# A change to a kernel

A Trainium2 kernel in raw Bass. Each change is traced through the code before it is run; then its result is given, and at the end why.

## The inputs

From the reference program:

~~~python
kernel_name = 'mk_flamingo_gated_d1_seqx_r4_c4e83a'
~~~

The reference program's inputs, by name, type and shape:

~~~text
x: float32 [8, 512, 256]
ctx_1024: float32 [8, 512, 256]
g_xattn: float32 [1]
g_ffn: float32 [1]
L0_xattn_Wq: float32 [256, 256]
L0_xattn_Wk: float32 [256, 256]
L0_xattn_Wv: float32 [256, 256]
L0_xattn_Wo: float32 [256, 256]
L0_ffn_Wg: float32 [256, 8]
L0_ffn_bg: float32 [8]
L0_ffn_W1: float32 [8, 256, 256]
L0_ffn_b1: float32 [8, 256]
L0_ffn_W2: float32 [8, 256, 256]
L0_ffn_b2: float32 [8, 256]
~~~

## The kernel

This version passes the check below. Parts that the changes do not touch are left out, as marked.

~~~python
from contextlib import ExitStack
import concourse.bass as bass
from concourse import mybir
ALU = mybir.AluOpType
ACT = mybir.ActivationFunctionType
AX = mybir.AxisListType
F32 = mybir.dt.float32
BF16 = mybir.dt.bfloat16
I32 = mybir.dt.int32
U32 = mybir.dt.uint32
P = 128
D = 256
KC = D // P
H = 16
EPS = 1e-5
T8 = 8
E = 8
DE = D + E
RING = 8
OUT = 8
EARLY = 2 * RING
SPREAD = 16 * T8
WARM = 7
LATE = 16 * (E // 2) * 3
W1 = KC * D + KC
W1_RING = 4
CAPPED = "an expert in the table is a count of at most E entries, capped at E - 1 where the table is made"
AHEAD = 3
YL_ORDER = (0, 2, 1)
TAB_TURNS = (EARLY // W1_RING - 2, 6)
MEAN, RSTD, TOK = D + E, D + E + 1, D + E + 2
ROW = D + E + 4
C_ID, C_TRI, C_REV, C_BASE, C_TRI8 = 0, P, 2 * P, 2 * P + 8, 2 * P + 16
C_TOK = C_TRI8 + 64
C_NUM = C_TOK + 32
C_BLK = C_NUM + E * 32
C_END = C_BLK + 2
def wait(eng, sem, value):
    if isinstance(value, int) and value <= 0:
        return
    eng.wait_ge(sem, value)
def wait_apart(eng, sem, value, passed):
    if isinstance(value, int) and value <= 0:
        return
    eng.wait_ge(sem, value)
    eng.sem_inc(passed, 1)
class Steps:
    def __init__(self, eng, sem, call, per_call):
        self.eng, self.sem, self.base, self.per, self.at = eng, sem, call * per_call, per_call, 0
    def then(self, ins, passed=None):
        ins.then_inc(self.sem, 1)
        self.at += 1
        assert self.at <= self.per
        if passed is None:
            self.eng.wait_ge(self.sem, self.base + self.at)
        else:
            wait_apart(self.eng, self.sem, self.base + self.at, passed)
def flamingo_block(nc, x, x_t, ctx_t, g_x, g_f, w_kv, w_qg, w_o, wo_t, bg, w1b, w2, b2, consts, out):
    tokens = x.shape[0]
    tiles = tokens // P
    pairs = tiles // 2
    region = P + tokens
    blocks = tiles + E - 1
    last_pair = pairs - 1
    last_batch = pairs // 2 - 1
    early_tiles = 2 * (last_pair - 3)
    assert EARLY * P <= early_tiles * P - E * (P - 1)
    x_v = x.rearrange("(p j) d -> p j d", p=P)
    rows = nc.dram_tensor("routed_rows", (E * region, ROW), F32).ap()
    with ExitStack() as stack:
        def sb(name, shape, dt=F32):
            return stack.enter_context(nc.sbuf_tensor("sb_" + name, shape, dt))
        def ps(name, shape):
            return stack.enter_context(nc.psum_tensor("ps_" + name, shape, F32))
        def sem(name):
            return stack.enter_context(nc.semaphore(name))
        cst = sb("cst", [P, C_END])
        wkv = sb("wkv", [P, 2, KC, D])
        wqg = sb("wqg", [P, KC, DE])
        wqg_c = sb("wqg_c", [P, KC, DE])
        wog = sb("wog", [P, KC, DE])
        mean_w = sb("mean_w", [P, P])
        bg_sb = sb("bg", [P, E])
        w2_sb = sb("w2", [P, E, KC, D])
        wo_sb = w2_sb[:, 0]
        b2_sb = sb("b2", [P, E, D])
        gates = sb("gates", [P, 2])
        tg = sb("tg", [P, 2])
        gelu_0 = sb("gelu_0", [P, 2])
        tri = sb("tri", [P, P], BF16)
        ones = sb("ones", [P, P], BF16)
        neg_half = sb("neg_half", [P, 2])
        x_sb = sb("x", [P, tiles, DE])
        ct = [sb(f"ct_{i}", [P, KC, 2, P]) for i in range(2)]
        xt = [sb(f"xt_{i}", [P, KC, 2, P]) for i in range(2)]
        st = sb("st", [P, 2, 6])
        mv = sb("mv", [P, 2, 2])
        ve = sb("ve", [P, 2])
        rstd = sb("rstd", [P, 2])
        q_n = sb("q_n", [P, 2, D])
        y_q = sb("y_q", [P, 16, 3, H])
        y_k = [sb(f"y_k_{i}", [P, 32 * H]) for i in range(2)]
        y_v = [sb(f"y_v_{i}", [P, 32 * H]) for i in range(2)]
        kb = [sb(f"kb_{i}", [P, T8, 32 * H]) for i in range(2)]
        vb = [sb(f"vb_{i}", [P, T8, 32 * H]) for i in range(2)]
        mx = sb("mx", [P, 32])
        pe_x = sb("pe_x", [P, 512])
        sm = sb("sm", [P, 32])
        rs = sb("rs", [P, 32])
        rt = sb("rt", [P, 32])
        at = sb("at", [P, 16, 3, H])
# ... lines 112 to 149 left out
        spare = wkv[:].rearrange("p v k c -> p (v k c)")
        xb = [sb(f"xb_{i}", [P, ROW])[:] for i in range(RING - 3)] + [spare[:, ROW * i:ROW * (i + 1)] for i in range(3)]
        xbn = [ct[0][:, i].rearrange("p s t -> p (s t)") for i in range(2)]
        xbt = [ct[1][:, i] for i in range(2)]
# ... lines 154 to 161 left out
        to = ps("to", [P, 512])
# ... lines 163 to 166 left out
        y_ps = [av[:, 0:D], to[:, 0:D]]
        y_last = [(y_ps[(blocks - 1) % 2][:, 0:P], 0, P), (h_ps[blocks % 2][:, 0:P], P, D)]
        lap_ps = qo[:, 960:992]
        def rows_of(j):
            return xs[j // 2][:, 2 * (j % 2):2 * (j % 2) + 2, :]
        def row_numbers(m):
            first = 4 if isinstance(m, int) and m == last_batch else 0
            return pos_i[:, first:first + 4]
        def rank_ps(m, first, end):
            bank = av if isinstance(m, int) and m == last_batch - 1 else qo[:, 448:512]
            return bank[:, first:end]
        cst_in, gate_in, late_in = sem("cst_in"), sem("gate_in"), sem("late_in")
# ... lines 179 to 203 left out
        pos_step, rank_read, pos_done = sem("pos_step"), sem("rank_read"), sem("pos_done")
        routed = sem("routed")
        pad_in = sem("pad_in")
        tab_step, tab_done, turned = sem("tab_step"), sem("tab_done"), sem("turned")
        left_done, taken_step, lap_step = sem("left_done"), sem("taken_step"), sem("lap_step")
        lap_done, lap_spread = sem("lap_done"), sem("lap_spread")
        xb_in = [sem(f"xb_in{i}") for i in range(RING)]
        w1_done = sem("w1_done")
        xbn_done, xbt_done, xbt_out = sem("xbn_done"), sem("xbt_done"), sem("xbt_out")
        h_done, gelu_done = sem("h_done"), sem("gelu_done")
        y_done, yb_done, yf_done, yl_done = sem("y_done"), sem("yb_done"), sem("yf_done"), sem("yl_done")
        stored = [sem(f"stored{i}") for i in range(OUT)]
        ident = cst[:, C_ID:C_ID + P]
        block = stack.enter_context(nc.Block(no_gpsimd_drain=True))
# ... lines 218 to 228 left out
        def has(k, shift):
            return not isinstance(k, int) or 0 <= k + shift < pairs
        def block_slots(eng, slot, skew, first=EARLY):
            with eng.Fori(first // RING, blocks // RING) as turn:
                for q in range(RING):
                    slot(RING * turn + q, q, turn)
            for b in range(blocks - blocks % RING, blocks + skew):
                slot(b, b % RING, b // RING)
        def divide(eng, n):
            eng.wait_ge(om_done, n + 1)
            eng.wait_ge(rt_done, n + 1)
            wait(eng, ot_done, n)
            eng.tensor_tensor(cn[:].rearrange("p u h i -> p h u i"), om[:].rearrange("p h (u i) -> p h u i", u=2),
                              rt[:].rearrange("p (u i) -> p u i", u=2).unsqueeze(1).broadcast_to([P, H, 2, H]),
                              ALU.mult).then_inc(cn_done, 1)
        def landed(sems, q, t, ahead, count):
            return sems[(q + ahead) % 2], count * (t + (q + ahead) // 2 + 1)
        def load_x(eng, n, i, count):
            wait(eng, x_in[i], count)
            eng.dma_start(x_sb[:, bass.ds(2 * n, 2), 0:D], x_v[:, bass.ds(2 * n, 2), :]).then_inc(x_in[i], 16)
        def load_ct(eng, n, i):
            wait(eng, kv_done, n - 1 if not isinstance(n, int) or n > 1 else 0)
            eng.dma_start(ct[i][:].rearrange("p a b c -> p (a b c)"),
                          ctx_t[bass.ds(n, 1)].rearrange("a p f -> p (a f)")).then_inc(ct_in[i], 16)
        def load_xt(eng, n, i):
            wait(eng, q_done, n - 1 if not isinstance(n, int) or n > 1 else 0)
            eng.dma_start(xt[i][:].rearrange("p a b c -> p (a b c)"),
                          x_t[bass.ds(n, 1)].rearrange("a p f -> p (a f)")).then_inc(xt_in[i], 16)
        def spread_k(eng, n, i, blocks_of):
            eng.wait_ge(yk_out, n + 1)
            for t in blocks_of:
                eng.dma_start(kb[i][H * t:H * t + H, t, :], y_k[i][H * t:H * t + H, :]).then_inc(kb_in[i], 16)
        def spread_v(eng, n, i, blocks_of):
            wait(eng, av_done, n - 1 if not isinstance(n, int) or n > 1 else 0)
            eng.wait_ge(yv_out, n + 1)
            for t in blocks_of:
# ... lines 265 to 267 left out
        def _(sp):
            def late_w2(e):
                sp.dma_start(w2_sb[:, bass.ds(e, 2)], w2[:, bass.ds(e, 2)]).then_inc(late_in, 16)
            def late_w1(e):
                sp.dma_start(w1_all[:, bass.ds(e, 2), :], w1b.rearrange("e p f -> p e f")[:, bass.ds(e, 2)]).then_inc(late_in, 16)
            def late_b2(e):
                sp.dma_start(b2_sb[:, bass.ds(e, 2), :].rearrange("p e d -> p (e d)"),
                             b2.rearrange("(e d) -> e d", d=D)[bass.ds(e, 2)].rearrange("e d -> (e d)").partition_broadcast(P)).then_inc(late_in, 16)
                sp.dma_start(rows.rearrange("(e r) w -> r e w", e=E)[0:P, bass.ds(e, 2)],
                             pad_row[:].unsqueeze(1).broadcast_to([P, 2, ROW])).then_inc(pad_in, 16)
# ... lines 278 to 292 left out
            def slot(k, q):
                spread_k(sp, k + 2, q, range(T8))
                spread_v(sp, k + 2, q, range(T8))
# ... lines 296 to 308 left out
            def fetch(b, q, turn):
                row = sp.value_load(tab[0:1, 0, bass.ds(b, 1)], min_val=0, max_val=(E - 1) * region + tokens)
                wait(sp, yf_done, b - RING + 1)
                sp.dma_start(xb[q], rows[bass.ds(row, P), :]).then_inc(xb_in[q], 16)
            sp.wait_ge(tab_done, TAB_TURNS[0])
            sp.wait_ge(routed, 32 * (last_pair - 3))
            for b in range(EARLY):
                fetch(b, b % RING, b // RING)
            sp.wait_ge(tab_done, sum(TAB_TURNS))
            sp.wait_ge(routed, 32 * pairs)
            sp.wait_ge(pad_in, 16 * E // 2)
            block_slots(sp, fetch, 0)
            for i in range(OUT):
                sp.wait_ge(stored[i], 16 * ((blocks + OUT - 1 - i) // OUT))
        @block.tensor
        def _(pe):
# ... lines 325 to 354 left out
            def project_q(n, i):
                wait(pe, qn_done, n)
                wait(pe, res_step, 3 * (n - 3) + 1 if not isinstance(n, int) or n > 2 else 0)
                project_264(xt[i], wqg_c, qo, q_done)
            def project_q_last():
                pe.wait_ge(xt_in[1], 16 * (pairs // 2))
                pe.wait_ge(yk_out, pairs)
                pe.wait_ge(yv_out, pairs)
                project_264(xt[1], wqg_c, pr, q_done)
# ... lines 364 to 391 left out
            def transpose_o(n):
                pe.wait_ge(cn_done, n + 1)
                wait(pe, ot_out, n)
                if isinstance(n, int) and n == 0:
                    pe.wait_ge(wog_ok, 1)
                for kc in range(KC):
# ... lines 398 to 402 left out
            def project_o(n):
                pe.wait_ge(ot_out, n + 1)
                pe.wait_ge(qn_done, n + 3)
                if isinstance(n, int) and n == 0:
                    pe.wait_ge(wog_ok, 1)
                project_264(ot, wog, qo, wo_done)
            def project_o_13(s):
                if s == 0:
                    pe.wait_ge(ot_out, last_pair - 1)
                    pe.wait_ge(res_step, 3 * (last_pair - 3) + 1)
                project_264(ot, wog, qo, wo_done, (s,))
# ... lines 414 to 423 left out
            def ranks(m):
                pe.wait_ge(oh_done, m + 1)
                if isinstance(m, int) and m == last_batch - 1:
                    pe.wait_ge(om_done, pairs)
                pe.matmul(rank_ps(m, 0, 5 * E), lhsT=tri[:], rhs=oh_b[:].rearrange("p s e -> p (s e)"), start=True, stop=False)
                for s in range(4):
                    last = pe.matmul(rank_ps(m, (s + 1) * E, 5 * E), lhsT=ones[:],
                                     rhs=oh_b[:, s].unsqueeze(1).broadcast_to([P, 4 - s, E]), start=False, stop=(s == 3))
                last.then_inc(rank_done, 1)
            def slot(k, q, t):
# ... lines 434 to 448 left out
                if has(k, -1):
                    project_o(k - 1)
                if q == 1 and has(k, -3):
                    ranks(t - 1)
                if isinstance(k, int) and k == 0:
                    wo_gates()
                pe.wait_ge(*landed(vb_in, q, t, 0, SPREAD))
# ... lines 456 to 463 left out
            def warm():
                pe.wait_ge(const_step, 1)
                for _ in range(WARM):
                    pe.matmul(av[:, 0:P], lhsT=mean_w[:], rhs=mean_w[:], start=True, stop=True)
            def pre():
                warm()
                project_first_k()
                pe.wait_ge(wq_in, 16)
                for kc in range(KC):
                    last = pe.matmul(qo[:, 0:DE], lhsT=mean_w[:], rhs=wqg[:, kc, :], start=(kc == 0), stop=(kc == KC - 1))
                last.then_inc(mean_done, 1)
                pe.wait_ge(wkv_in[1], 16)
                project_first_v(0)
                pe.wait_ge(wqg_ok, 1)
                pe.wait_ge(xt_in[0], 16)
                project_q(0, 0)
                project_first_v(1)
                pe.wait_ge(ct_in[1], 16)
                pe.wait_ge(yk_out, 1)
                project_kv(1, 1, 0)
                pe.wait_ge(yv_out, 1)
                project_kv(1, 1, 1)
                pe.wait_ge(cst_in, 16)
                pe.wait_ge(zero_ok, 1)
            def end():
                n = last_pair - 1
                pe.wait_ge(kb_in[0], SPREAD * (pairs // 2))
                scores(n, 0)
                project_q_last()
                transpose_o(n - 1)
                transpose_a(n)
                project_o_13(0)
                pe.wait_ge(vb_in[0], SPREAD * (pairs // 2))
                values(n, 0)
                pe.wait_ge(kb_in[1], SPREAD * (pairs // 2))
                scores(n + 1, 1)
                transpose_o(n)
                project_o_13(1)
                project_o_14(0)
                transpose_a(n + 1)
                project_o_14(1)
                pe.wait_ge(vb_in[1], SPREAD * (pairs // 2))
                values(n + 1, 1)
                pe.wait_ge(late_in, LATE)
                pe.wait_ge(tab_done, TAB_TURNS[0])
                transpose_b(0, 0)
                transpose_b(1, 1)
                layer1(0, 0, 0)
                transpose_o(n + 1)
                layer1(1, 1, 0)
                transpose_b(2, 0)
                project_o_15(0)
                ranks(last_batch - 1)
                project_o_15(1)
                layer2(0, 0)
                transpose_b(3, 1)
            def transpose_b(b, i):
                pe.wait_ge(xbn_done, b + 1)
                wait(pe, xbt_out, b - 1)
                if isinstance(b, int) and b == 0:
                    pe.wait_ge(res_step, 3 * (last_pair - 1) + 1)
                for kc in range(KC):
                    last = pe.transpose(x_t_ps[i][:, kc * P:(kc + 1) * P], xbn[i][:, kc * P:(kc + 1) * P], ident)
                last.then_inc(xbt_done, 1)
            def layer1(b, q, turn):
                i = q % 2
                pe.wait_ge(xbt_out, b + 1)
                pe.wait_ge(w1_done, b + 1)
                wait(pe, gelu_done, b - 1)
                for ic in range(KC):
                    for kc in range(KC):
                        last = pe.matmul(h_ps[i][:, ic * P:(ic + 1) * P],
                                         lhsT=w1_sb[q % W1_RING][:, kc * D + ic * P:kc * D + (ic + 1) * P],
                                         rhs=xbt[i][:, kc, :], start=(kc == 0), stop=(kc == KC - 1))
                last.then_inc(h_done, 1)
            def layer2(b, i):
                ex = pe.value_load(tab[0:1, 1, bass.ds(b, 1)], min_val=0, max_val=E - 1)
                pe.wait_ge(gelu_done, b + 1)
                if isinstance(b, int) and b > blocks - AHEAD + 1:
                    pe.wait_ge(yf_done, b - 1)
                else:
                    wait(pe, yb_done, b - 1)
                if isinstance(b, int) and b == 0:
                    pe.wait_ge(rank_read, 2 * last_batch)
                if isinstance(b, int) and b == 1:
                    pe.wait_ge(ot_out, pairs)
                parts = y_last if isinstance(b, int) and b == blocks - 1 else [(y_ps[i], 0, D)]
                for dst, first, end in parts:
                    for ic in range(KC):
                        last = pe.matmul(dst, lhsT=ht[i][:, ic, :],
                                         rhs=w2_sb[:, bass.ds(ex, 1), ic, first:end].rearrange("p a d -> p (a d)"),
                                         start=(ic == 0), stop=(ic == KC - 1))
                    last.then_inc(y_done, 1)
            def expert_slot(b, q, turn):
                i = q % 2
                known = isinstance(b, int)
                if not known or b < blocks:
                    layer1(b, q, turn)
                if not known or b > 0:
                    layer2(b - 1, 1 - i)
                if not known or b + 2 < blocks:
                    transpose_b(b + 2, i)
            slots(pe, pre, slot, end)
            for b in range(2, EARLY):
                if b == 5:
                    layer1(5, 5, 0)
                    layer2(4, 0)
                    pe.wait_ge(res_step, 3 * last_pair + 1)
                    ranks(last_batch)
                    transpose_b(7, 1)
                else:
                    expert_slot(b, b % RING, b // RING)
                if b == RING + 6:
                    pe.wait_ge(lap_done, 1)
                    pe.matmul(lap_ps, lhsT=ones[:], rhs=lap_d[:], start=True, stop=True).then_inc(lap_spread, 1)
            block_slots(pe, expert_slot, 1)
        @block.scalar
        def _(act):
            def scale_q(n, src=qo):
                act.wait_ge(q_done, n + 1)
                act.wait_ge(ln_pow, n + 1)
                wait(act, yq_out, n)
                act.copy(x_sb[:, bass.ds(2 * n, 2), D:DE], src[:].rearrange("p (s c) -> p s c", s=2)[:, :, D:DE])
                for s in range(2):
                    last = act.activation(q_n[:, s, :], src[:, 512 * s:512 * s + D], ACT.Copy, scale=rstd[:, s:s + 1])
                last.then_inc(qn_done, 1)
            def exps(n):
                act.wait_ge(sub_done, n + 1)
                act.activation(pe_x[:], pe_x[:], ACT.Exp, scale=float(H) ** -0.5).then_inc(exp_done, 1)
            def copy_at(n):
                act.wait_ge(at_done, n + 1)
                wait(act, av_done, n)
                act.copy(at[:, :, 0:3:2, :], tr[:].rearrange("p (a u i) -> p a u i", a=16, u=2)).then_inc(at_out, 1)
            def copy_ot(n, dst=ot):
                act.wait_ge(ot_done, n + 1)
                if dst is ot:
                    wait(act, wo_done, n if not isinstance(n, int) or n < last_pair else n - 1)
                act.copy(dst[:].rearrange("p k s (c t) -> p k (s c) t", c=4),
                         to[:].rearrange("p (k t b) -> p k b t", k=KC, b=T8)).then_inc(ot_out, 1)
            def slot(k, q, t):
                if has(k, 3):
                    load_ct(act, k + 3, 1 - q)
                if has(k, 2):
                    load_x(act, k + 2, q, 16 * (t + 1))
                    load_xt(act, k + 2, q)
                exps(k)
                if has(k, -1):
                    copy_ot(k - 1)
                if has(k, 1):
                    scale_q(k + 1)
                copy_at(k)
            def pre():
                act.dma_start(wkv[:, 0, 0, :], w_kv[0][:, 0, :]).then_inc(first_in, 16)
                act.dma_start(wkv[:, 0, 1, :], w_kv[0][:, 1, :]).then_inc(wkv_in[0], 16)
                act.dma_start(wkv[:, 1], w_kv[1]).then_inc(wkv_in[1], 16)
                load_x(act, 0, 0, 0)
                act.wait_ge(const_step, 1)
                act.activation(gelu_0[:], mean_w[:, 0:2], ACT.Exp)
                load_x(act, 1, 1, 0)
                act.dma_start(wo_sb, w_o).then_inc(wo_in, 16)
                act.dma_start(wog[:, :, 0:D], wo_t).then_inc(wo_in, 16)
                act.dma_start(gates[:, 0:1], g_x.partition_broadcast(P)).then_inc(gate_in, 16)
                act.dma_start(gates[:, 1:2], g_f.partition_broadcast(P)).then_inc(gate_in, 16)
                act.dma_start(bg_sb[:], bg.partition_broadcast(P)).then_inc(gate_in, 16)
                act.wait_ge(zero_ok, 1)
                act.wait_ge(kb_clear[0], 1)
                spread_k(act, 0, 0, range(4))
                scale_q(0)
                load_ct(act, 2, 0)
                act.wait_ge(vb_clear[0], 1)
                spread_v(act, 0, 0, range(1, T8, 2))
                act.wait_ge(gate_in, 48)
                act.activation(tg[:], gates[:], ACT.Tanh).then_inc(tanh_ok, 1)
            def expert_slot(b, q, turn):
                i = q % 2
                known = isinstance(b, int)
                if not known or b < blocks:
                    gelu(b, q)
                if not known or b + 2 < blocks:
                    copy_xbt(b + 2, i)
                if not known and q == 1:
                    act.wait_ge(tab_done, turn + 1)
                if not known or b + 3 < blocks:
                    copy_w1(b + 3, q + 3)
            def copy_w1(b, q):
                ex = act.value_load(tab[0:1, 1, bass.ds(b, 1)], min_val=0, max_val=E - 1)
                wait(act, gelu_done, b - W1_RING + 1)
                act.copy(w1_sb[q % W1_RING], w1_all[:, bass.ds(ex, 1), :].rearrange("p a f -> p (a f)")).then_inc(w1_done, 1)
            def gelu(b, q):
                i = q % 2
                act.wait_ge(h_done, b + 1)
                wait(act, y_done, b - 1)
# ... lines 656 to 659 left out
            def copy_xbt(b, i):
                act.wait_ge(xbt_done, b + 1)
                wait(act, h_done, b - 1)
                act.copy(xbt[i][:].rearrange("p a b -> p (a b)"), x_t_ps[i]).then_inc(xbt_out, 1)
            def end():
                n = last_pair - 1
                exps(n)
                copy_ot(n - 1)
                copy_at(n)
                scale_q(n + 1, pr)
                spread_v(act, n + 1, 1, range(1, T8, 2))
                copy_ot(n, ot_14)
                exps(n + 1)
                copy_at(n + 1)
                act.activation(gelu_0[:], tg[:], ACT.Gelu)
                act.wait_ge(tab_done, TAB_TURNS[0])
                act.wait_ge(late_in, LATE)
                copy_w1(0, 0)
                copy_xbt(0, 0)
                copy_xbt(1, 1)
                copy_w1(1, 1)
                gelu(0, 0)
                copy_ot(n + 1)
                copy_xbt(2, 0)
                copy_w1(2, 2)
            slots(act, pre, slot, end, last=4)
            copy_w1(3, 3)
            for b in range(1, W1_RING):
                expert_slot(b, b, 0)
            loop = blocks // W1_RING - 1
            with act.Fori(0, loop) as turn:
                for q in range(W1_RING):
                    expert_slot(W1_RING * turn + (W1_RING + q), q, turn)
            for b in range(W1_RING * (loop + 1), blocks):
                expert_slot(b, b % W1_RING, 0)
        @block.vector
        def _(dve):
# ... lines 697 to 708 left out
            def turn_k(n, i):
                dve.wait_ge(kv_done, n + 1)
                dve.transpose(y_k[i][:].rearrange("p (t j) -> p j t", j=H),
                              pr[:].rearrange("p (s v h j) -> p v j s h", s=2, v=2, h=H)[:, 0]).then_inc(yk_out, 1)
            def turn_v(n, i):
                dve.transpose(y_v[i][:].rearrange("p (t h) -> p h t", h=H),
                              pr[:].rearrange("p (s v h j) -> p v h s j", s=2, v=2, h=H)[:, 1]).then_inc(yv_out, 1)
# ... lines 716 to 728 left out
            def scores_of():
                return so[:].rearrange("p (t j) -> p t j", j=H)
            def largest(n):
                dve.wait_ge(score_done, n + 1)
                dve.tensor_reduce(mx[:], scores_of(), AX.X, ALU.max).then_inc(max_done, 1)
# ... lines 734 to 738 left out
            def sums(n):
                dve.wait_ge(exp_done, n + 1)
                dve.tensor_reduce(sm[:], pe_x[:].rearrange("p (t j) -> p t j", j=H), AX.X, ALU.add).then_inc(sum_done, 1)
# ... lines 742 to 746 left out
            def turn_inverse(n):
                dve.wait_ge(inv_done, n + 1)
                wait(dve, cn_done, n)
                dve.transpose(rt[:], rs[:]).then_inc(rt_done, 1)
            def turn_o(n):
                wait(dve, cn_done, n)
                dve.wait_ge(av_done, n + 1)
                dve.transpose(om[:], av[:].rearrange("p (t h) -> p h t", h=H)).then_inc(om_done, 1)
            def residual(n, j, src=qo):
                if isinstance(n, int) and n == last_pair - 1:
                    dve.wait_ge(routed, 32 * (n - 2))
                else:
                    wait(dve, routed, 32 * (n - 3) if not isinstance(n, int) or n > 3 else 0)
                if isinstance(n, int) and n == 0:
                    dve.wait_ge(tanh_ok, 1)
                dve.wait_ge(wo_done, n + 1)
                dve.scalar_tensor_tensor(rows_of(j)[:, :, 0:DE], src[:].rearrange("p (s c) -> p s c", s=2)[:, :, 0:DE],
                                         tg[:, 0:1], x_sb[:, bass.ds(2 * n, 2), :], ALU.mult, ALU.add).then_inc(res_step, 1)
            def stats_1(n, j):
                dve.wait_ge(res_step, 3 * n + 1)
                for s in range(2):
                    last = dve.bn_stats(st1[:, s, :], rows_of(j)[:, s, 0:D])
                last.then_inc(res_step, 1)
            def stats_2(n, j):
                wait_apart(dve, res_step, 3 * n + 2, passed_dve)
                for s in range(2):
                    last = dve.bn_aggr(rows_of(j)[:, s, MEAN:RSTD + 1], st1[:, s, :])
                last.then_inc(res_step, 1)
            def wide(ap):
                return ap.unsqueeze(1).broadcast_to([P, 4, E])
            def deep(ap):
                return ap.unsqueeze(2).broadcast_to([P, 4, E])
            def pick_1(m, xs):
                dve.wait_ge(res_pow, 2 * m + 2)
                dve.tensor_tensor(lg[:], xs[:, :, D:DE], deep(xs[:, :, RSTD]), ALU.mult).then_inc(pick_step, 1)
                dve.tensor_copy(xs[:, :, TOK], cst[:, bass.ds(C_TOK + 4 * m, 4)])
            def pick_2(m):
                dve.wait_ge(pick_step, 6 * m + 1)
                dve.tensor_tensor(lg[:], lg[:], wide(bg_sb[:]), ALU.add).then_inc(pick_step, 1)
            def pick_3(m):
                dve.wait_ge(pick_step, 6 * m + 2)
                dve.tensor_reduce(lm[:], lg[:], AX.X, ALU.max).then_inc(pick_step, 1)
            def pick_4(m):
                dve.wait_ge(pick_step, 6 * m + 3)
                dve.tensor_tensor(le[:], lg[:], deep(lm[:]), ALU.is_equal).then_inc(pick_step, 1)
            def pick_5(m):
                dve.wait_ge(pick_step, 6 * m + 4)
                dve.tensor_tensor(le[:], le[:], wide(cst[:, C_REV:C_REV + E]), ALU.mult).then_inc(pick_step, 1)
            def pick_6(m):
                dve.wait_ge(pick_step, 6 * m + 5)
                dve.tensor_reduce(lw[:], le[:], AX.X, ALU.max).then_inc(pick_step, 1)
            def pick_7(m):
                dve.wait_ge(pick_step, 6 * m + 6)
                wait(dve, rank_done, m)
                dve.tensor_tensor(oh_b[:, 0:4, :], le[:], deep(lw[:]), ALU.is_equal).then_inc(oh_done, 1)
            def read_ranks(m):
                dve.wait_ge(rank_done, m + 1)
                dve.tensor_tensor(rb[:], rank_ps(m, 0, 4 * E).rearrange("p (s e) -> p s e", s=4), wide(base[:]), ALU.add).then_inc(rank_read, 1)
            def place_1(m):
                dve.wait_ge(rank_read, 2 * m + 1)
                dve.tensor_tensor(base[:], rank_ps(m, 4 * E, 5 * E), base[:], ALU.add).then_inc(rank_read, 1)
                dve.tensor_tensor(rb[:], rb[:], oh_b[:, 0:4, :], ALU.mult).then_inc(pos_step, 1)
            def place_2(m):
                dve.wait_ge(pos_step, 2 * m + 1)
                dve.tensor_reduce(pos[:], rb[:], AX.X, ALU.add).then_inc(pos_step, 1)
            def place_3(m):
                dve.wait_ge(pos_step, 2 * m + 2)
                if not isinstance(m, int) or m < last_batch:
                    wait(dve, routed, 64 * m)
                dve.tensor_copy(row_numbers(m), pos[:]).then_inc(pos_done, 1)
            b_num, b_rows = cst[:, C_BLK:C_BLK + 1], cst[:, C_BLK + 1:C_BLK + 2]
            def tab_wait(which, step):
                dve.wait_ge(tab_step, 8 * which + step)
# ... lines 820 to 825 left out
            def tab_2(which):
                tab_wait(which, 1)
                dve.tensor_reduce(nb[:], nbm[:], AX.X, ALU.add).then_inc(tab_step, 1)
            def tab_2b():
                tab_wait(1, 2)
                dve.tensor_tensor(nb[:], nb[:], taken[:], ALU.subtract).then_inc(left_done, 1)
                dve.wait_ge(left_done, 1)
# ... lines 833 to 838 left out
            def tab_4(which):
                tab_wait(which, 3)
                dve.tensor_reduce(cum[:, 0, :], cmm[:], AX.X, ALU.add).then_inc(tab_step, 1)
# ... lines 842 to 852 left out
            def tab_7(which):
                tab_wait(which, 6)
                dve.tensor_scalar(tab_f[:, 1, 0:1], tab_f[:, 1, 0:1], float(E - 1), None, ALU.min)
                dve.tensor_tensor(at_row[:], at_row[:], mine[:], ALU.mult).then_inc(tab_step, 1)
            def tab_8(which):
                tab_wait(which, 7)
                dve.tensor_reduce(tab_f[:, 0, 0:1], at_row[:], AX.X, ALU.add).then_inc(tab_step, 1)
            def tab_9(which):
                tab_wait(which, 8)
                dve.transpose(tab_t[:].rearrange("p a b -> p (a b)"),
                              tab_f[:].rearrange("p a b -> p (a b)")).then_inc(turned, 1)
            def tab_10(which):
                dve.wait_ge(turned, which + 1)
                first, count = ((0, EARLY), (EARLY, 32))[which]
                dve.tensor_copy(tab[:, :, first:first + count], tab_t[:, :, 0:count]).then_inc(tab_done, TAB_TURNS[which])
            def taken_1():
                tab_wait(0, 5)
                dve.tensor_scalar(cum_e[:], cum[:], float(EARLY), None, ALU.min).then_inc(taken_step, 1)
            def taken_2():
                dve.wait_ge(taken_step, 1)
                dve.tensor_tensor(taken[:], cum_e[:, 0, :], cum_e[:, 1, :], ALU.subtract).then_inc(taken_step, 1)
            def taken_3():
                dve.wait_ge(taken_step, 2)
                dve.scalar_tensor_tensor(start[:], taken[:], float(P), cst[:, C_BASE:C_BASE + E],
                                         ALU.mult, ALU.add).then_inc(taken_step, 1)
            def lap_1():
                dve.wait_ge(tab_done, sum(TAB_TURNS))
                dve.scalar_tensor_tensor(past[:], slack[:], b_rows, mine[:], ALU.add, ALU.mult).then_inc(lap_step, 1)
            def lap_2():
                dve.wait_ge(lap_step, 1)
                dve.tensor_reduce(lap[:], past[:], AX.X, ALU.add).then_inc(lap_step, 1)
            def lap_3():
                dve.wait_ge(lap_step, 2)
                dve.tensor_scalar(lap_d[:], cst[:, C_ID:C_ID + 32], lap[:], None, ALU.mult).then_inc(lap_done, 1)
            def lap_4():
                dve.wait_ge(lap_spread, 1)
                dve.tensor_scalar(skip[:, EARLY:EARLY + 32], lap_ps, b_num, 2.0 * tokens, ALU.is_gt, ALU.mult).then_inc(lap_step, 1)
            def norm_b(b, q, turn):
                i = q % 2
# ... lines 892 to 895 left out
            def experts(b):
                _, four = nc.values_load_multi_w_load_instructions(tab[0:1, 1, bass.ds(b, 4)], engines=[mybir.EngineType.DVE],
                                                                   min_val=0, max_val=E - 1,
                                                                   skip_runtime_bounds_check_because=CAPPED)
                return four
            def finish(b, q, nth, ex):
                i, j = q % 2, q % OUT
                if ex is None:
                    ex = dve.value_load(tab[0:1, 1, bass.ds(b, 1)], min_val=0, max_val=E - 1)
                dve.wait_ge(y_done, b + 1)
                wait(dve, stored[j], 16 * nth)
                dve.tensor_tensor(yo[i][:], y_ps[i],
                                  b2_sb[:, bass.ds(ex, 1), :].rearrange("p a d -> p (a d)"), ALU.add).then_inc(yb_done, 1)
                dve.tensor_tensor(tok_i[j][:], xb[q][:, TOK:TOK + 1], skip[:, bass.ds(b, 1)], ALU.add)
                dve.wait_ge(yb_done, b + 1)
                dve.scalar_tensor_tensor(yf[j], yo[i][:], tg[:, 1:2], xb[q][:, 0:D], ALU.mult, ALU.add).then_inc(yf_done, 1)
            def yl(b):
                return y_q[:].rearrange("p a b h -> p (a b h)")[:, 0:D] if b == blocks - 1 else yo[b % 2][:]
            def prepare(b):
                j = b % OUT
                x_b = xb[b % RING]
                ex = dve.value_load(tab[0:1, 1, b:b + 1], min_val=0, max_val=E - 1)
                if b < blocks - 1:
                    dve.wait_ge(yf_done, b - 1)
                dve.wait_ge(stored[j], 16 * (b // OUT))
                dve.scalar_tensor_tensor(yl(b), b2_sb[:, bass.ds(ex, 1), :].rearrange("p a d -> p (a d)"), tg[:, 1:2],
                                         x_b[:, 0:D], ALU.mult, ALU.add).then_inc(yl_done, 1)
                dve.tensor_tensor(tok_i[j][:], x_b[:, TOK:TOK + 1], skip[:, b:b + 1], ALU.add)
            def finish_ahead(b):
                i, j = b % 2, b % OUT
                dve.wait_ge(yl_done, YL_ORDER.index(b - (blocks - AHEAD)) + 1)
                parts = y_last if b == blocks - 1 else [(y_ps[i], 0, D)]
                for nth, (src, first, end) in enumerate(parts):
                    dve.wait_ge(y_done, b + nth + 1)
                    last = dve.scalar_tensor_tensor(yf[j][:, first:end], src, tg[:, 1:2], yl(b)[:, first:end], ALU.mult, ALU.add)
                last.then_inc(yf_done, 1)
            def slot(k, c, t):
                batch = t - 1 if c % 2 == 1 and has(k, -3) else None
                q = c % 2
                j1, j2, rows_b = (c - 1) % 4, (c - 2) % 4, xs[(c - 3) % 4 // 2]
# ... lines 936 to 948 left out
                turn_inverse(k)
                if batch is not None:
                    pick_3(batch)
                    pick_4(batch)
                    pick_5(batch)
                    pick_6(batch)
                    pick_7(batch)
                if has(k, 1):
                    turn_q(k + 1)
                if has(k, 2):
                    stats_x_1(k + 2, q, t + 1)
                    wait_k(q, t)
                    turn_k(k + 2, q)
                if batch is not None:
                    read_ranks(batch)
                    place_1(batch)
                if has(k, 2):
                    stats_x_2(k + 2)
                if batch is not None:
                    place_2(batch)
                if has(k, 2):
                    wait_v(q, t)
                    turn_v(k + 2, q)
                if batch is not None:
                    place_3(batch)
                if isinstance(k, int) and k == 0:
                    setup_late()
                if has(k, -1):
                    residual(k - 1, j1)
            def end():
                n, m = last_pair - 1, last_batch - 1
                turn_o(n - 1)
                stats_1(n - 2, (n - 2) % 4)
                stats_2(n - 2, (n - 2) % 4)
                largest(n)
                shift(n)
                tab_1(0, m)
                sums(n)
                tab_2(0)
                invert(n)
                tab_3(0)
                turn_inverse(n)
                tab_4(0)
                tab_5(0)
                turn_q(n + 1)
                tab_6(0)
                tab_7(0)
                turn_o(n)
                divide(dve, n)
                tab_8(0)
                tab_9(0)
                tab_10(0)
                largest(n + 1)
                shift(n + 1)
                residual(n - 1, (n - 1) % 4)
                stats_1(n - 1, (n - 1) % 4)
                sums(n + 1)
                stats_2(n - 1, (n - 1) % 4)
                invert(n + 1)
                residual(n, n % 4, pr)
                norm_b(0, 0, 0)
                norm_b(1, 1, 0)
                turn_inverse(n + 1)
                stats_1(n, n % 4)
                turn_o(n + 1)
                divide(dve, n + 1)
                stats_2(n, n % 4)
                pick_1(m, xs[m % 2])
                norm_b(2, 2, 0)
                pick_2(m)
                taken_1()
                pick_3(m)
                taken_2()
                pick_4(m)
                taken_3()
                pick_5(m)
                pick_6(m)
                pick_7(m)
                norm_b(3, 3, 0)
                four[:] = experts(0)
                read_ranks(m)
                place_1(m)
                residual(n + 1, (n + 1) % 4)
                place_2(m)
                stats_1(n + 1, (n + 1) % 4)
                place_3(m)
                stats_2(n + 1, (n + 1) % 4)
            def wait_k(q, t):
                dve.wait_ge(*landed(kb_in, q, t, 0, SPREAD))
            def wait_v(q, t):
                dve.wait_ge(*landed(vb_in, q, t, 0, SPREAD))
            def pre():
                dve.memset(mean_w[:], 1.0 / D).then_inc(const_step, 1)
                dve.memset(neg_half[:], -0.5)
                dve.memset(ones[:], 1.0)
                dve.memset(y_q[:, :, 1, :], 0.0)
                dve.memset(at[:, :, 1, :], 0.0).then_inc(zero_ok, 1)
                dve.memset(kb[0][:].rearrange("p t f -> p (t f)"), 0.0).then_inc(kb_clear[0], 1)
                for i in range(2):
                    dve.memset(xs[i][:, :, TOK + 1], 0.0)
                dve.memset(oh_b[:, 4, :], 0.0)
                dve.memset(tab_f[:], 0.0)
                dve.memset(skip[:], 0.0)
                dve.memset(pad_row[:], 0.0).then_inc(const_step, 1)
                turn_first(0)
                dve.wait_ge(wq_in, 16)
                dve.wait_ge(mean_done, 1)
                dve.tensor_tensor(wqg_c[:], wqg[:], qo[:, 0:DE].unsqueeze(1).broadcast_to([P, KC, DE]),
                                  ALU.subtract).then_inc(wqg_ok, 1)
                stats_x_1(0, 0, 0)
                stats_x_2(0)
                turn_first(1)
                stats_x_1(1, 1, 0)
                stats_x_2(1)
                turn_q(0)
                turn_k(1, 1)
                turn_v(1, 1)
                dve.wait_ge(cst_in, 16)
                dve.tensor_copy(tri[:], cst[:, C_TRI:C_TRI + P])
                dve.wait_ge(const_step, 2)
                dve.tensor_copy(base[:], cst[:, C_BASE:C_BASE + E])
                dve.memset(pad_row[:, TOK:TOK + 1], 2.0 * tokens).then_inc(consts_ok, 1)
            def setup_late():
                dve.wait_ge(wo_in, 32)
                dve.wait_ge(wog_done, 1)
                dve.tensor_copy(wog[:, :, D:DE], to[:, 0:KC * E].rearrange("p (c e) -> p c e", c=KC)).then_inc(wog_ok, 1)
            four = []
            def ahead(b, q, turn):
                if not isinstance(b, int) or b + 3 < blocks:
                    norm_b(b + 3, (q + 3) % RING, turn + (q + 3) // RING)
            def behind(b, q, turn):
                known = isinstance(b, int)
                if q % 4 == 1 and (not known or 1 < b <= blocks - 3):
                    four[:] = experts(b - 1)
                ex = four[(q - 1) % 4] if four and (known or q > 0) else None
                if known and b > blocks - AHEAD:
                    finish_ahead(b - 1)
                elif not known or b > 0:
                    finish(b - 1, (q - 1) % RING, RING // OUT * turn + (q - 1) // OUT, ex)
                if known and blocks - AHEAD <= b < blocks - 1:
                    prepare(b)
                if known and b == blocks - AHEAD:
                    prepare(blocks - 1)
            def expert_slot(b, q, turn):
                ahead(b, q, turn)
                behind(b, q, turn)
            slots(dve, pre, slot, end, first=6, step=4)
            dve.wait_ge(late_in, LATE)
            m = last_batch
            expert_slot(1, 1, 0)
            ahead(2, 2, 0)
            pick_1(m, xs[m % 2])
            pick_2(m)
            pick_3(m)
            behind(2, 2, 0)
            ahead(3, 3, 0)
            pick_4(m)
            pick_5(m)
            pick_6(m)
            behind(3, 3, 0)
            ahead(4, 4, 0)
            pick_7(m)
            behind(4, 4, 0)
            ahead(5, 5, 0)
            read_ranks(m)
            place_1(m)
            place_2(m)
            place_3(m)
            behind(5, 5, 0)
            ahead(6, 6, 0)
            tab_1(1, m + 1)
            tab_2(1)
            behind(6, 6, 0)
            ahead(7, 7, 0)
            tab_2b()
            tab_3(1)
            tab_4(1)
            behind(7, 7, 0)
            ahead(8, 0, 1)
            tab_5(1)
            tab_6(1)
            behind(8, 0, 1)
            ahead(9, 1, 1)
            tab_7(1)
            tab_8(1)
            behind(9, 1, 1)
            ahead(10, 2, 1)
            tab_9(1)
            tab_10(1)
            behind(10, 2, 1)
            for b in range(RING + 3, EARLY):
                if b == RING + 4:
                    lap_1()
                    lap_2()
                    lap_3()
                if b == RING + 7:
                    lap_4()
                expert_slot(b, b % RING, b // RING)
            dve.wait_ge(lap_step, 3)
            block_slots(dve, expert_slot, 1)
        @block.gpsimd
        def _(pool):
            def pow_x(n):
                wait(pool, qn_done, n)
                wait_apart(pool, ln_step, 2 * n + 2, passed_pool)
                pool.tensor_scalar(ve[:], mv[:, :, 1], EPS, None, ALU.add).then_inc(ln_var, 1)
                pool.wait_ge(ln_var, n + 1)
                pool.tensor_tensor(rstd[:], ve[:], neg_half[:], ALU.pow).then_inc(ln_pow, 1)
            def pow_x1(n, j):
                wait(pool, res_pow, n)
                wait_apart(pool, res_step, 3 * n + 3, passed_pool)
                pool.tensor_scalar(ve1[:], rows_of(j)[:, :, RSTD], EPS, None, ALU.add).then_inc(res_var, 1)
                pool.wait_ge(res_var, n + 1)
                pool.tensor_tensor(rows_of(j)[:, :, RSTD], ve1[:], neg_half[:], ALU.pow).then_inc(res_pow, 1)
            def route_tile(j, s, batch):
                c = 2 * (j % 2) + s
                pool.indirect_dma_start(rows, bass.IndirectOffsetOnAxis(ap=row_numbers(batch)[:, c:c + 1], axis=0),
                                        rows_of(j)[:, s, :], None).then_inc(routed, 16)
            def route(j, batch):
                wait_apart(pool, pos_done, batch + 1, passed_pool)
                for s in range(2):
                    route_tile(j, s, batch)
            def route_nth(batch, i):
                if i == 0:
                    wait_apart(pool, pos_done, batch + 1, passed_pool)
                route_tile(2 * (batch % 2) + i // 2, i % 2, batch)
            def slot(k, c, t):
                if has(k, -1):
                    divide(pool, k - 1)
                if has(k, -2):
                    pow_x1(k - 2, (c - 2) % 4)
                if has(k, -4):
                    route(c, t - 2)
                if has(k, 2):
                    pow_x(k + 2)
            def end():
                n, m = last_pair - 1, last_batch - 1
                divide(pool, n - 1)
                for j in range(2):
                    route(2 * ((m - 1) % 2) + j, m - 1)
                pow_x1(n - 2, (n - 2) % 4)
                pow_x1(n - 1, (n - 1) % 4)
                pow_x1(n, n % 4)
                for i in range(2):
                    route_nth(m, i)
                pow_x1(n + 1, (n + 1) % 4)
                for i in range(2, 4):
                    route_nth(m, i)
            def pre():
                pool.memset(vb[0][:].rearrange("p t f -> p (t f)"), 0.0).then_inc(vb_clear[0], 1)
                pool.memset(kb[1][:].rearrange("p t f -> p (t f)"), 0.0).then_inc(kb_clear[1], 1)
                pool.wait_ge(zero_ok, 1)
                pow_x(0)
                pool.memset(vb[1][:].rearrange("p t f -> p (t f)"), 0.0).then_inc(vb_clear[1], 1)
                pow_x(1)
            limit = pool.to_reg(tokens - 1)
            def store(b, q, turn):
                j = q % OUT
                if isinstance(b, int) and b >= EARLY:
                    pool.wait_ge(yf_done, b + 1)
                else:
                    wait_apart(pool, yf_done, b + 1, passed_pool)
                pool.indirect_dma_start(out, bass.IndirectOffsetOnAxis(ap=tok_i[j][:, 0:1], axis=0),
                                        yf[j], None, bounds_check=limit, oob_is_err=False).then_inc(stored[j], 16)
            slots(pool, pre, slot, end, first=4, last=4, step=4)
            for b in range(EARLY):
                store(b, b % RING, b // RING)
                if b == 3:
                    for i in range(4):
                        route_nth(last_batch, i)
                        if i % 2 == 1:
                            pool.wait_ge(routed, 32 * pairs - 16 * (3 - i))
                elif b % 2 == 1:
                    pool.wait_ge(stored[(b - 1) % OUT], 16 * ((b - 1) // OUT + 1))
            block_slots(pool, store, 0)
def kernel(x, ctx_1024, g_xattn, g_ffn, L0_xattn_Wq, L0_xattn_Wk, L0_xattn_Wv, L0_xattn_Wo, L0_ffn_Wg,
           L0_ffn_bg, L0_ffn_W1, L0_ffn_b1, L0_ffn_W2, L0_ffn_b2):
    import concourse.bacc as bacc
    import numpy as np
    from concourse.bass_utils import run_bass_kernel_spmd
    a = {k: np.asarray(v) for k, v in locals().items() if k in (
        "x", "ctx_1024", "g_xattn", "g_ffn", "L0_xattn_Wq", "L0_xattn_Wk", "L0_xattn_Wv", "L0_xattn_Wo",
        "L0_ffn_Wg", "L0_ffn_bg", "L0_ffn_W1", "L0_ffn_b1", "L0_ffn_W2", "L0_ffn_b2")}
    shape = a["x"].shape
    tokens = shape[0] * shape[1]
    tiles = tokens // P
    pairs = tiles // 2
    region = P + tokens
    def chunked(w):
        return np.moveaxis(w.reshape(w.shape[:-2] + (KC, P, w.shape[-1])), -3, -2)
    ctx_t = a["ctx_1024"].reshape(P, pairs, 2, KC, P).transpose(1, 4, 3, 2, 0).reshape(pairs, P, KC * 2 * P)
    x_t = a["x"].reshape(P, pairs, 2, KC, P).transpose(1, 4, 3, 2, 0).reshape(pairs, P, KC * 2 * P)
    w_kv = np.stack([chunked(a["L0_xattn_Wk"].T), chunked(a["L0_xattn_Wv"].T)])
    w_qg = chunked(np.concatenate([a["L0_xattn_Wq"].T, a["L0_ffn_Wg"]], axis=1))
    w1 = chunked(a["L0_ffn_W1"]).reshape(E, P, KC * D)
    b1 = a["L0_ffn_b1"].reshape(E, KC, P).transpose(0, 2, 1)
    w1b = np.concatenate([w1, b1], axis=2)
    w2 = chunked(a["L0_ffn_W2"]).transpose(1, 0, 2, 3)
    p = np.arange(P)
    consts = np.zeros((P, C_END), np.float32)
    consts[:, C_ID:C_ID + P] = np.eye(P)
    consts[:, C_TRI:C_TRI + P] = p[:, None] < p[None, :]
    consts[:, C_REV:C_REV + E] = E - np.arange(E)
    consts[:, C_BASE:C_BASE + E] = region * np.arange(E) + P
    consts[:, C_TRI8:C_TRI8 + E * E] = (np.arange(E)[None, :] <= np.arange(E)[:, None]).reshape(-1)
    consts[:, C_TOK:C_TOK + tiles] = tiles * p[:, None] + np.arange(tiles)[None, :]
    consts[:, C_NUM:C_NUM + E * 32] = (region * np.arange(E)[:, None] + P + P * np.arange(32)[None, :]).reshape(-1)
    consts[:, C_BLK:C_BLK + 2] = np.stack([p, P * p], axis=1)
    ins = {
        "x_in": a["x"].reshape(tokens, D), "xt_in_": x_t, "ctx_in": ctx_t, "gx_in": a["g_xattn"], "gf_in": a["g_ffn"],
        "wkv_in": w_kv, "wqg_in": w_qg, "wo_in_": chunked(a["L0_xattn_Wo"]),
        "wot_in": chunked(a["L0_xattn_Wo"].T), "bg_in": a["L0_ffn_bg"], "w1_in_": w1b,
        "w2_in": w2, "b2_in": a["L0_ffn_b2"].reshape(-1), "consts_in": consts,
    }
    ins = {k: np.ascontiguousarray(v) for k, v in ins.items()}
    nc = bacc.Bacc("TRN2", target_bir_lowering=False, num_devices=1)
    aps = [nc.dram_tensor(k, v.shape, mybir.dt.from_np(v.dtype), kind="ExternalInput").ap() for k, v in ins.items()]
    out = nc.dram_tensor("out_rows", (tokens, D), F32, kind="ExternalOutput").ap()
    flamingo_block(nc, *aps, out)
    r = run_bass_kernel_spmd(nc, [ins], core_ids=[0])
    return r.results[0]["out_rows"].reshape(shape)
~~~

## The check

Each version is built for the chip and then run in the instruction-level simulator with its race detector on. The run must end, and the outputs must be finite and agree with the reference within bounds. A version can fail by a data race, a semaphore race, a deadlock, NaN or inf, wrong values, a read of memory that it has not written, or a refusal by the build. The simulator fills memory that was never written with NaN and refuses most reads of bytes that still belong to an earlier tile.

## Change 1, to the kernel above

~~~diff
--- before.py
+++ after.py
@@ -26,7 +26,7 @@
 W1_RING = 4
 CAPPED = "an expert in the table is a count of at most E entries, capped at E - 1 where the table is made"
 AHEAD = 3
-YL_ORDER = (0, 2, 1)
+YL_ORDER = (2, 0, 1)
 TAB_TURNS = (EARLY // W1_RING - 2, 6)
 MEAN, RSTD, TOK = D + E, D + E + 1, D + E + 2
 ROW = D + E + 4
@@ -567,9 +567,9 @@
             for b in range(2, EARLY):
                 if b == 5:
                     layer1(5, 5, 0)
-                    layer2(4, 0)
                     pe.wait_ge(res_step, 3 * last_pair + 1)
                     ranks(last_batch)
+                    layer2(4, 0)
                     transpose_b(7, 1)
                 else:
                     expert_slot(b, b % RING, b // RING)
@@ -1028,10 +1028,10 @@
                 four[:] = experts(0)
                 read_ranks(m)
                 place_1(m)
+                place_2(m)
+                place_3(m)
                 residual(n + 1, (n + 1) % 4)
-                place_2(m)
                 stats_1(n + 1, (n + 1) % 4)
-                place_3(m)
                 stats_2(n + 1, (n + 1) % 4)
             def wait_k(q, t):
                 dve.wait_ge(*landed(kb_in, q, t, 0, SPREAD))
@@ -1087,7 +1087,7 @@
                     finish(b - 1, (q - 1) % RING, RING // OUT * turn + (q - 1) // OUT, ex)
                 if known and blocks - AHEAD <= b < blocks - 1:
                     prepare(b)
-                if known and b == blocks - AHEAD:
+                if known and b == blocks - AHEAD - 1:
                     prepare(blocks - 1)
             def expert_slot(b, q, turn):
                 ahead(b, q, turn)
@@ -1106,8 +1106,8 @@
             pick_5(m)
             pick_6(m)
             behind(3, 3, 0)
+            pick_7(m)
             ahead(4, 4, 0)
-            pick_7(m)
             behind(4, 4, 0)
             ahead(5, 5, 0)
             read_ranks(m)
@@ -1189,10 +1189,9 @@
                 pow_x1(n - 2, (n - 2) % 4)
                 pow_x1(n - 1, (n - 1) % 4)
                 pow_x1(n, n % 4)
-                for i in range(2):
-                    route_nth(m, i)
+                route_nth(m, 0)
                 pow_x1(n + 1, (n + 1) % 4)
-                for i in range(2, 4):
+                for i in range(1, 4):
                     route_nth(m, i)
             def pre():
                 pool.memset(vb[0][:].rearrange("p t f -> p (t f)"), 0.0).then_inc(vb_clear[0], 1)
@@ -1214,11 +1213,12 @@
             for b in range(EARLY):
                 store(b, b % RING, b // RING)
                 if b == 3:
+                    pool.wait_ge(stored[2], 16)
                     for i in range(4):
                         route_nth(last_batch, i)
                         if i % 2 == 1:
                             pool.wait_ge(routed, 32 * pairs - 16 * (3 - i))
-                elif b % 2 == 1:
+                elif b == 1 or b > 3 and b % 3 == 0:
                     pool.wait_ge(stored[(b - 1) % OUT], 16 * ((b - 1) // OUT + 1))
             block_slots(pool, store, 0)
 def kernel(x, ctx_1024, g_xattn, g_ffn, L0_xattn_Wq, L0_xattn_Wk, L0_xattn_Wv, L0_xattn_Wo, L0_ffn_Wg,
~~~

### Trace

1. The diff, in order.
- `YL_ORDER` becomes (2, 0, 1): it sets the `yl_done` thresholds in `finish_ahead`.
- PE at b == 5: `layer2(4, 0)` moves behind `ranks(last_batch)`. It touches `qo[:, 448:512]`, `y_ps[0]`, `rank_done`, `y_done`.
- DVE `end`: `place_2(m)` and `place_3(m)` move ahead of `residual(n + 1)`. They touch `rb`, `pos`, `pos_i`, `pos_done`, `routed`.
- `prepare(blocks - 1)` moves one slot earlier: `y_q`, `tok_i`, `stored`.
- `pick_7` of the last batch moves ahead of `ahead(4, 4, 0)`: `oh_b`, `oh_done`.
- Pool `end`: `route_nth(m, 1)` moves behind `pow_x1(n + 1)`.
- Pool stores: an added wait on `stored[2]`, and different throttle waits.

2. Sizes: `C_TOK` leaves 32 columns, and the EARLY assertion with 32 tiles reads 2048 <= 3072 - 1016. So tiles 32, pairs 16, `last_pair` 15, `last_batch` 7, blocks 39. On PE and DVE the static tail of `block_slots` runs b = 32..39.

3. Does each `yl_done` threshold match its producer? The new order is slot 35: prepare(38); slot 36: prepare(36); slot 37: prepare(37). `YL_ORDER.index` gives 38 -> 1, 36 -> 2, 37 -> 3. `finish_ahead(36)` waits 2, (37) waits 3, (38) waits 1. All agree with program order on one FIFO engine.

4. Is block 38 available in slot 35? `ahead(35)` runs `norm_b(38, 6, ...)` first; its wait lines are left out, but it consumes `xb[6]` ahead of prepare on the same engine. SP's `fetch(38)` needs `yf_done` 31, made in slot 31. `prepare(38)` waits `stored[6]` >= 64, which is stores 6, 14, 22, 30; store 30 needs only `yf_done` 31. Its `yl` is `y_q`, idle after attention, so `yo` is untouched. `tok_i[6]` and `yf[6]` are free by that wait. `skip` is settled by `dve.wait_ge(lap_step, 3)`. The later prepares keep `yf_done` 35 and 36, protecting `yo[0]` and `yo[1]`.

5. Can the PE swap lock up? `ranks(7)` waits `oh_done` 8 and `res_step` 46. `pick_7(7)` follows `behind(3)`, i.e. finish(2), needing `y_done` 3 from PE slot 3. None needs layer2(4). DVE's `read_ranks(7)` waits `rank_done` 8, then `behind(5)` waits `y_done` 5, which PE gives next. ACT slot 5 waits `y_done` 4, from PE slot 4. No cycle.

6. Does `ranks(7)` lose protection of its bank? The last other reader of `qo` is `residual(15)`, covered by `pe.wait_ge(res_step, 3 * last_pair + 1)`, which still stands ahead. `y_ps` lies in `av` and `to`, so layer2(4) beside DVE's `rank_ps` read is in other banks. The definitions of `h_ps` and `x_t_ps` are left out; both are already in use in PE `end` when `project_o_15` runs, and the relative place of their transposes and layer1(5) to ranks is unchanged. The matmul with `start=True` clears bits of a bank with no open group.

7. `pick_7(7)` earlier: the write of `oh_b` waits `rank_done` 7 for PE's reads. DVE's own read in `place_1(6)` is finished, since `place_2(6)` waited `pos_step` 13. `le` and `lw` come under `pick_step` 48. Closed.

8. `place_3(6)` waits `routed` 384, meaning 24 tiles of batches 0..5. Pool issues batch 5 ahead of pow_x1(12), needing neither residual(15) nor batch 6. Could batch 6 fill that count falsely? The Trainium skill's DMA page warns about two in-flight DMAs sharing a semaphore. Batch 6 needs `pos_done` 7, produced only after 384 has been observed, so exactly 384 had been issued. `residual(15)` waits for 384 again; that threshold is already met, and batch 6 increments only go higher. It writes `xs[1]`, while batch 6 routes `xs[0]`.

9. Pool `end`: tile (6, 0) goes out, then `pow_x1(15)` waits `res_step` 48. DVE reaches stats_2(15) without needing tiles 1..3. `pow_x1(15)` writes `rows_of(3)` in `xs[1]`, disjoint from `xs[0]`. `pos_i[:, 0:4]` is not rewritten, since batch 7 takes 4:8.

10. Pool stores: `stored[2]` >= 16 follows store(2), already issued. Later waits: b = 6: `stored[5]` 16; b = 9: `stored[0]` 32; b = 12: `stored[3]` 32; b = 15: `stored[6]` 32; each store is issued before its wait. Did the removed waits guard reuse? `finish` itself keeps `wait(dve, stored[j], 16 * nth)`, so reuse of `yf[j]` and `tok_i[j]`, and the second increment on a slot semaphore, stay ordered. Batch 7's waits 480 and 512 equal the totals issued there. The late loop has no throttle and allows up to eight stores in flight; the early part has fewer.

11. Forecast: no fault found. The riskiest new access is the early `place_3(6)` and the routing it releases; `wait(dve, routed, 64 * m)` closes it. Next is prepare(38), closed by its `stored[6]` wait and the new `YL_ORDER`. A pass is expected.

Verdict before the run: it passes the check (chance of passing: 88 in 100).

### Result

The version passed the check.

## Why change 1 passed

A near version failed with a semaphore race:

~~~text
SemaphoreRace: Pool (I-5266) waits for semaphore $166 routed >= 400, which can be met by Pool (I-5254) (incremented it to 400) and also by Pool (I-5263) (incremented it to 416): on hardware the wait may pass after either.
~~~

From that version to this one:

~~~diff
--- before.py
+++ after.py
@@ -1185,16 +1185,13 @@
                 n, m = last_pair - 1, last_batch - 1
                 divide(pool, n - 1)
-                route(2 * ((m - 1) % 2), m - 1)
+                for j in range(2):
+                    route(2 * ((m - 1) % 2) + j, m - 1)
                 pow_x1(n - 2, (n - 2) % 4)
-                route(2 * ((m - 1) % 2) + 1, m - 1)
                 pow_x1(n - 1, (n - 1) % 4)
                 pow_x1(n, n % 4)
                 route_nth(m, 0)
                 pow_x1(n + 1, (n + 1) % 4)
-                route_nth(m, 1)
-                pool.wait_ge(routed, 64 * m + 16)
-                route_nth(m, 2)
-                route_nth(m, 3)
-                pool.wait_ge(routed, 64 * m + 48)
+                for i in range(1, 4):
+                    route_nth(m, i)
             def pre():
                 pool.memset(vb[0][:].rearrange("p t f -> p (t f)"), 0.0).then_inc(vb_clear[0], 1)
@@ -1222,8 +1219,7 @@
                         if i % 2 == 1:
                             pool.wait_ge(routed, 32 * pairs - 16 * (3 - i))
-                elif b % 2 == 1:
+                elif b == 1 or b > 3 and b % 3 == 0:
                     pool.wait_ge(stored[(b - 1) % OUT], 16 * ((b - 1) // OUT + 1))
-            for b in range(EARLY, blocks):
-                store(b, b % RING, b // RING)
+            block_slots(pool, store, 0)
 def kernel(x, ctx_1024, g_xattn, g_ffn, L0_xattn_Wq, L0_xattn_Wk, L0_xattn_Wv, L0_xattn_Wo, L0_ffn_Wg,
            L0_ffn_bg, L0_ffn_W1, L0_ffn_b1, L0_ffn_W2, L0_ffn_b2):
~~~

The easiest place to break is `routed`, a single semaphore shared by all routing DMAs. With m = 6, the near version issued `route_nth(m, 0)` (I-5254, to 400) and `route_nth(m, 1)` (I-5263, to 416), then waited for `64 * m + 16` = 400 (I-5266). Nothing made the first finish before the second was issued, so either can meet that wait.

The rule comes from the message. The Trainium skill's DMA page agrees: two DMAs in flight on one semaphore can fill each other's count.

This version drops both partial waits of batch 6. Its remaining waits ask for totals that no later DMA can supply early. `place_3(6)` waits `wait(dve, routed, 64 * m)`, 384, and only then releases `pos_done` 7, which batch 6 needs. So 384 has been reached before any increment towards 400 is issued. `residual(14)`, `residual(15)` and SP's first wait also ask for 384, which the same order protects. In batch 7, `32 * pairs - 16 * (3 - i)` gives 480 after two DMAs and 512 after four, each equal to everything issued so far.

Moving `place_3(6)` ahead of `residual(15)` is sound: the latter writes `xs[1]`, whose batch 5 reads ended by 384, while batch 6 reads `xs[0]`. The simulator's pass does not establish a chip result; that was not run.

The trace in hindsight. The forecast was right. Step 8 decided it: "Batch 6 needs `pos_done` 7, produced only after 384 has been observed". Step 10 adds that 480 and 512 equal the totals issued.

In step 10, "the early part has fewer" holds: the reuse wait allows only the last eight stores to be in flight, and once eight stores have been issued, some of those eight have already been waited for (stores 0, 2, 5, 8, 11 and 14 are named by the throttles). Step 4 leaned on left-out `norm_b` waits, step 6 on left-out `h_ps` and `x_t_ps` definitions. The pass settles for the checker the doubts on the moved `prepare(38)`, the PE swap and the thinner store waits.

To carry over. When routing DMAs that share one semaphore are reordered or their waits changed, compare each wait's value with the total issued by then. A smaller value, unless the waiting engine already knows it met from its earlier waits, needs a chain that holds back the later DMAs until it has been reached.
